# A change to a kernel

A Trainium2 kernel in Tile for eight cores. Each change is traced through the code before it is run; then its result is given, and at the end why.

## The inputs

From the reference program:

~~~python
kernel_name = 'mk_adaln_d1_jaxref_r8_f227fe'
~~~

The reference program's inputs, by name, type and shape, before any split over the cores:

~~~text
L0_attn_x: bfloat16 [16, 512, 128]
L0_attn_wave_w: bfloat16 [16, 128]
L0_attn_wave_b: bfloat16 [16]
L0_attn_kernel_w: bfloat16 [512, 128]
L0_attn_kernel_b: bfloat16 [512]
L0_attn_out_w: bfloat16 [128, 128]
L0_ffn_w12: bfloat16 [8, 512, 128]
L0_ffn_w3: bfloat16 [8, 128, 256]
L0_ffn_gate_w: bfloat16 [8, 128]
L0_c: bfloat16 [16, 128]
L0_wmod: bfloat16 [128, 768]
~~~

## The kernel

This version passes the check below.

~~~python
from concourse import mybir
import concourse.bass as bass
import numpy as np
A = mybir.AluOpType
ACT = mybir.ActivationFunctionType
F32 = mybir.dt.float32
BF = mybir.dt.bfloat16
F16 = mybir.dt.float16
U16 = mybir.dt.uint16
I16 = mybir.dt.int16
I32 = mybir.dt.int32
def input_shard_spec():
    ax = ("core_a", "core_b", "hbm")
    return {"L0_attn_x": (ax, None, None), "L0_c": (ax, None)}
GROUPS = [(a, bg) for a in (1, 2, 0, 3) for bg in (4, 0)]
POOL_U = ()
DUP1 = False
DX1 = False
def _on_act(a, b):
    return GROUPS.index((a, b // 4 * 4)) % 4 != 3
def _tables():
    cu = np.zeros((65, 4, 8, 16, 8), np.float32)
    for a in range(4):
        for b in range(8):
            sg = -1.0 if _on_act(a, b) else 1.0
            for h in range(8):
                for t in range(2):
                    cu[t * 8 + h, a, b, :, h] = sg * (128 * a + 8 * np.arange(16) + b)
                    cu[16 + t * 8 + h, a, b, :, h] = sg
            if sg < 0:
                cu[64, a, b] = 32.0
    cm = np.zeros((65, 8, 16, 8), np.float32)
    k = np.arange(16)
    for h in range(8):
        for t in range(2):
            r0, r1, r2, r3 = [qn * 16 + t * 8 + h for qn in range(4)]
            for n in range(4):
                thr = 8.0 * (16 * n + k - 32)
                sg = 1.0 if n < 2 else -1.0
                cm[r0, n, :, h] = sg * thr
                cm[r2, n, :, h] = sg
            cm[r0, 0, 0, h] = cm[r2, 0, 0, h] = 0
            cm[r0, 2, 0, h] = cm[r2, 2, 0, h] = 0
            cm[r1, 4, :, h] = 1.0
            cm[r0, 5, :, h] = -512.0
            cm[r1, 5, :, h] = -1.0
            cm[r0, 6, :, h] = 32768.0
            cm.reshape(65, 8, 128)[r3, 7, 16 * h:16 * h + 16] = 1.0
    cm[64, 0:2] = -0.5
    cm[64, 2:4] = 32.5
    cm[64, 0, 0, :] = 64.0
    cm[64, 2, 0, :] = 64.0
    cm[64, 4] = -0.5
    cm[64, 5] = 32.5
    lt = np.zeros((128, 4), np.float32)
    for p in range(128):
        for r in range(4):
            lt[p, r] = 8 * (p % 64) + 4 * (p // 64) + r
    bm = np.zeros((16, 8, 8, 16), np.float32)
    for h in range(8):
        bm[:, h, h] = 1.0
    return cu.reshape(65, 4096), cm.reshape(65, 1024), lt, bm.reshape(128, 128)
def _bf(a):
    import ml_dtypes
    return np.ascontiguousarray(a).astype(ml_dtypes.bfloat16)
def raw(t, off, dims):
    a = t[:]
    return bass.AP(tensor=a.tensor, offset=a.offset + off, ap=[list(a.ap[0])] + [list(d) for d in dims])
def _body(tc, ins, outs, dbg=None):
    nc = tc.nc
    x_d, c_d, wmod_d = ins["L0_attn_x"], ins["L0_c"], ins["L0_wmod"]
    cu, cm, lt, bm = _tables()
    cu_d = nc.inline_tensor(cu.astype(np.float16), name="cu_t")
    cm_d = nc.inline_tensor(cm.astype(np.float16), name="cm_t")
    lt_d = nc.inline_tensor(lt, name="lt_t")
    bm_d = nc.inline_tensor(bm, name="bm_t")
    id_d = nc.inline_tensor(_bf(np.eye(128)), name="id_t")
    idh_d = nc.inline_tensor(np.eye(128, dtype=np.float16), name="idh_t")
    jr_d = nc.inline_tensor(_bf(np.eye(128)[:, ::-1]), name="jr_t")
    import contextlib
    es = contextlib.ExitStack()
    cst = es.enter_context(tc.sbuf_pool(name="cst", bufs=1))
    per = es.enter_context(tc.sbuf_pool(name="per", bufs=1))
    wrk = es.enter_context(tc.sbuf_pool(name="wrk", bufs=2))
    pu = es.enter_context(tc.psum_pool(name="pu", bufs=2))
    pm = es.enter_context(tc.psum_pool(name="pm", bufs=3))
    py = es.enter_context(tc.psum_pool(name="py", bufs=1))
    def mm():
        return pm.tile([128, 512], F32, name="mm", tag="mm")
    def mmb(dt):
        return pm.tile([128, 1024], dt, name="mmb", tag="mm")
    def chain_ps(b, dt=F32):
        n = 512 if dt == F32 else 1024
        if b:
            return pu.tile([128, n], dt, name="cps", tag="ups")
        return pm.tile([128, n], dt, name="cps", tag="mm")
    V, G, S, T = nc.vector, nc.gpsimd, nc.scalar, nc.tensor
    warm = cst.tile([1, 2], F32, name="warm")
    V.memset(warm[:], 0.0)
    S.activation(warm[:], warm[:], ACT.Silu)
    SY, SC, GQ = nc.sync, nc.scalar, nc.gpsimd
    def load(eng, shape, dt, name, src, view=None):
        t = cst.tile(shape, dt, name=name)
        eng.dma_start(out=(view(t) if view else t[:]), in_=src)
        return t
    xt = [per.tile([128, 4, 128], BF, name=f"xt{b}") for b in range(2)]
    def load_x(b, engs):
        for g in range(2):
            src = x_d[b, :, :].rearrange("(q g r) c -> g q (r c)", g=2, r=4)[g]
            engs[g].dma_start(out=xt[b][64 * g:64 * g + 64].rearrange("p r c -> p (r c)"), in_=src)
    ccol = load(SY, [128, 2], BF, "ccol", c_d[:, :].rearrange("b c -> c b"))
    load_x(0, (SY, SC))
    wmod = load(SC, [128, 768], BF, "wmod", wmod_d[:, :])
    ident = load(SY, [128, 128], BF, "ident", id_d[:, :])
    kbrow = load(SY, [1, 8, 64], BF, "kbrow", ins["L0_attn_kernel_b"][:].rearrange("(o n) -> o n", o=1), lambda t: t[:].rearrange("o h k -> o (h k)"))
    kw = load(SC, [128, 4, 128], BF, "kw", ins["L0_attn_kernel_w"][:, :].rearrange("(n p) c -> p n c", p=128))
    wg = cst.tile([24, 128], BF, name="wg")
    SY.dma_start(out=wg[0:16, :], in_=ins["L0_attn_wave_w"][:, :])
    SY.dma_start(out=wg[16:24, :], in_=ins["L0_ffn_gate_w"][:, :])
    wbrow = load(SY, [1, 16], BF, "wbrow", ins["L0_attn_wave_b"][:].rearrange("(o n) -> o n", o=1))
    ltab = load(SY, [128, 4], F32, "ltab", lt_d[:, :])
    load_x(1, (SY, SY))
    identh = load(SY, [128, 128], F16, "identh", idh_d[:, :])
    jrev = load(SY, [128, 128], BF, "jrev", jr_d[:, :])
    cut = load(SY, [65, 4, 8, 128], F16, "cut", cu_d[:, :], lambda t: t[:].rearrange("p a b c -> p (a b c)"))
    cmt = cst.tile([65, 8, 128], F16, name="cmt")
    ow = cst.tile([128, 128], BF, name="ow")
    bmk = cst.tile([128, 128], F32, name="bmk")
    def late_loads():
        SY.dma_start(out=cmt[:].rearrange("p a c -> p (a c)"), in_=cm_d[:, :])
        SY.dma_start(out=ow[:], in_=ins["L0_attn_out_w"][:, :])
        SY.dma_start(out=bmk[:], in_=bm_d[:, :])
    ones = cst.tile([1, 512], BF, name="ones")
    G.memset(ones[:], 1.0)
    nhalf = cst.tile([128, 4], F32, name="nhalf")
    V.memset(nhalf[:], -0.5)
    b32 = cst.tile([128, 2], F32, name="b32")
    V.memset(b32[:, 0:1], 32.0)
    V.memset(b32[:, 1:2], 2097152.0)
    X, dX, X0, X5, scr, prm, pks = [], [], [], [], [], [], []
    for b in range(2):
        X.append(per.tile([128, 36, 128], BF, name=f"X{b}"))
        dX.append(per.tile([128, 4, 8, 128], BF, name=f"dX{b}"))
        X0.append(per.tile([128, 128], BF, name=f"Xl{b}"))
        X5.append(per.tile([128, 128], BF, name=f"Xh{b}"))
        prm.append(per.tile([65, 16, 64], F16, name=f"prm{b}"))
        scr.append(nc.dram_tensor(f"xscr{b}", [16, 4 * 9 * 128], BF))
        pks.append(per.tile([128, 4, 65], F16, name=f"pk{b}"))
        V.memset(pks[b][:, :, 64:65], 1.0)
        (G, V)[b].memset(X[b][:].rearrange("p x c -> p (x c)").bitcast(F32), 0.0)
    KKs = [per.tile([128, 4, 16, 64], BF, name=f"KK{b}") for b in range(2)]
    kf = KKs[1][:].rearrange("p a r q -> p (a r q)").rearrange("p (h n c) -> p h n c", h=2, c=128)
    w12 = [kf[:, h] for h in range(2)]
    w3 = dX[1][:, 0:2].rearrange("p a x c -> p (a x c)").rearrange("p (a c) -> p a c", c=256)
    bprow = dX[1][0:1, 2:4].rearrange("p a x c -> p (a x c)")[:, 0:1280].rearrange("p (k h) -> p k h", h=8)
    every = [[v[:, 2048 * h:2048 * h + 2048].rearrange("p (R f) -> p R f", R=8) for h in range(2)]
             for v in (X[0][:].rearrange("p x c -> p (x c)"), dX[0][:].rearrange("p a x c -> p (a x c)"))]
    def ffn_loads():
        for h in range(2):
            SY.dma_start(out=w12[h].rearrange("p (x n) c -> p x (n c)", n=2), in_=ins["L0_ffn_w12"][4 * h:4 * h + 4, :, :].rearrange("e (s p n) c -> p (e s) (n c)", p=128, n=2))
        SY.dma_start(out=w3, in_=ins["L0_ffn_w3"][:, :, :].rearrange("e p f -> p e f"))
    sc = cst.tile([128, 2], F32, name="sc")
    S.activation(sc[:], ccol[:], ACT.Silu)
    sch = cst.tile([128, 2], BF, name="sch")
    V.tensor_copy(out=sch[:], in_=sc[:])
    scl = cst.tile([128, 2], BF, name="scl")
    V.tensor_tensor(out=scl[:], in0=sc[:], in1=sch[:], op=A.subtract)
    sb_ = cst.tile([128, 2, 2, 128], BF, name="sb_")
    V.tensor_copy(out=sb_[:, 0], in_=sch[:].unsqueeze(2).to_broadcast([128, 2, 128]))
    V.tensor_copy(out=sb_[:, 1], in_=scl[:].unsqueeze(2).to_broadcast([128, 2, 128]))
    mod = cst.tile([128, 2, 3, 128], F32, name="mod")
    for b in range(2):
        ps = mm()
        T.matmul(ps[:, 0:384], sb_[:, 0, b, :], wmod[:, 0:384], start=True, stop=False)
        T.matmul(ps[:, 0:384], sb_[:, 1, b, :], wmod[:, 0:384], start=False, stop=True)
        S.copy(mod[:, b].rearrange("p s c -> p (s c)"), ps[:, 0:384])
        V.tensor_scalar(out=mod[:, b, 1], in0=mod[:, b, 1], scalar1=1.0, scalar2=None, op0=A.add)
    owTg, mcol = [], cst.tile([128, 3, 2], F32, name="mcol")
    sbc = cst.tile([128, 2, 2], BF, name="sbc")
    gwm = cst.tile([128, 2, 2, 8], BF, name="gwm")
    def gates():
        def fix(m_, g_):
            G.tensor_scalar(out=g_, in0=m_, scalar1=0.0, scalar2=2.0, op0=A.is_ge, op1=A.mult)
            G.tensor_scalar(out=g_, in0=g_, scalar1=-1.0, scalar2=None, op0=A.add)
            G.tensor_tensor(out=m_, in0=g_, in1=m_, op=A.mult)
            G.tensor_scalar(out=m_, in0=m_, scalar1=0.25, scalar2=None, op0=A.max)
            G.tensor_tensor(out=m_, in0=g_, in1=m_, op=A.mult)
        g_ = wrk.tile([128, 2, 128], F32, name="gsg", bufs=1)
        fix(mod[:, :, 2], g_[:])
        for b in range(2):
            t = cst.tile([128, 128], BF, name=f"owTg{b}")
            G.tensor_tensor(out=t[:], in0=owT[:], in1=mod[:, b, 2], op=A.mult)
            owTg.append(t)
        ps = mm()
        for i in range(3):
            T.matmul(ps[:, 2 * i:2 * i + 2], wmod[:, 384 + 128 * i:512 + 128 * i], sch[:], start=True, stop=False)
            T.matmul(ps[:, 2 * i:2 * i + 2], wmod[:, 384 + 128 * i:512 + 128 * i], scl[:], start=False, stop=True)
        V.tensor_copy(out=mcol[:].rearrange("p i b -> p (i b)"), in_=ps[:, 0:6])
        gt = wrk.tile([128, 2], F32, name="gt", bufs=1)
        fix(mcol[:, 2, :], gt[:])
        G.tensor_scalar(out=mcol[:, 1, :], in0=mcol[:, 1, :], scalar1=1.0, scalar2=None, op0=A.add)
        G.tensor_copy(out=sbc[:, 0, :], in_=mcol[:, 0, :])
        G.tensor_tensor(out=sbc[:, 1, :], in0=mcol[:, 0, :], in1=sbc[:, 0, :], op=A.subtract)
        gf = wrk.tile([128, 2, 8], F32, name="gf", bufs=1)
        for b in range(2):
            G.tensor_scalar(out=gf[:, b, :], in0=wgT[:, 16:24], scalar1=mcol[:, 1, b:b + 1], scalar2=None, op0=A.mult)
        G.tensor_copy(out=gwm[:, 0], in_=gf[:])
        G.tensor_tensor(out=gwm[:, 1], in0=gf[:], in1=gwm[:, 0], op=A.subtract)
    ps = mmb(BF)
    T.transpose(ps[:, 0:24], wg[:], ident[0:24, 0:24])
    wgT = cst.tile([128, 24], BF, name="wgT")
    V.tensor_copy(out=wgT[:], in_=ps[:, 0:24])
    wpad = cst.tile([128, 128, 8], BF, name="wpad")
    wd = cst.tile([128, 64, 8], BF, name="wd")
    bd = cst.tile([1, 64, 8], BF, name="bd")
    HT = cst.tile([128, 128], BF, name="HT")
    owT = cst.tile([128, 128], BF, name="owT")
    def kernel_weights():
        S.copy(bprow[:, 32:96, :], kbrow[:].rearrange("o h k -> o k h"))
        S.copy(bprow[:, 0:32, :], bprow[:, 32:33, :].to_broadcast([1, 32, 8]))
        S.copy(bprow[:, 96:160, :], bprow[:, 95:96, :].to_broadcast([1, 64, 8]))
        bp_d = nc.dram_tensor("bpad_scr", [1, 1280], BF)
        SY.dma_start(out=bp_d[:, :], in_=bprow.rearrange("o k h -> o (k h)"))
        SY.dma_start(out=HT[:], in_=bass.AP(tensor=bp_d[:, :].tensor, offset=0, ap=[[8, 128], [1, 128]]))
    def kernel_weights2():
        ps = mmb(BF)
        for n in range(4):
            T.transpose(ps[:, 128 * n:128 * n + 128], kw[:, n, :], ident[:])
        V.tensor_copy(out=wpad[:, 32:96, :], in_=ps[:, 0:512].rearrange("p (h k) -> p k h", h=8))
        V.tensor_copy(out=wpad[:, 0:32, :], in_=wpad[:, 32:33, :].to_broadcast([128, 32, 8]))
        V.tensor_copy(out=wpad[:, 96:128, :], in_=wpad[:, 95:96, :].to_broadcast([128, 32, 8]))
    def kernel_weights3():
        for w_, d_ in ((wpad[:, 32:96, :], wd), (bprow[:, 32:96, :], bd)):
            V.tensor_tensor(out=d_[:, 1:32, :], in0=w_[:, 0:31, :], in1=w_[:, 1:32, :], op=A.subtract)
            V.tensor_copy(out=d_[:, 0:1, :], in_=w_[:, 31:32, :])
            V.tensor_tensor(out=d_[:, 33:64, :], in0=w_[:, 33:64, :], in1=w_[:, 32:63, :], op=A.subtract)
            V.tensor_copy(out=d_[:, 32:33, :], in_=w_[:, 32:33, :])
        ps = mmb(BF)
        T.transpose(ps[:, 0:128], ow[:], ident[:])
        S.copy(owT[:], ps[:, 0:128])
    def normalize(src, tag):
        st = wrk.tile([128, 4, 6], F32, name="st" + tag, tag="st")
        mv = wrk.tile([128, 4, 2], F32, name="mv" + tag, tag="mv")
        for r in range(4):
            V.bn_stats(out=st[:, r, :], in_=src[:, r, :])
        for r in range(4):
            V.bn_aggr(out=mv[:, r, :], in_=st[:, r, :])
        rs = wrk.tile([128, 4], F32, name="rs" + tag, tag="rs")
        V.tensor_scalar(out=rs[:], in0=mv[:, :, 1], scalar1=1e-5, scalar2=None, op0=A.add)
        G.tensor_tensor(out=rs[:], in0=rs[:], in1=nhalf[:], op=A.pow)
        h = wrk.tile([128, 4, 128], F32, name="h" + tag, tag="f5")
        for r in range(4):
            V.tensor_scalar(out=h[:, r, :], in0=src[:, r, :], scalar1=mv[:, r, 0:1], scalar2=rs[:, r:r + 1], op0=A.subtract, op1=A.mult)
        return h
    def split(h, tag):
        hh = wrk.tile([128, 4, 128], BF, name="hh" + tag, tag="hh")
        S.copy(hh[:], h[:])
        hl = wrk.tile([128, 4, 128], BF, name="hl" + tag, tag="hl")
        V.tensor_tensor(out=hl[:], in0=h[:], in1=hh[:], op=A.subtract)
        return hh, hl
    def flip(t_, late):
        ps = chain_ps(late, BF)
        for r in range(4):
            T.transpose(ps[:, 128 * r:128 * r + 128], t_[:, r, :], ident[:])
        return ps
    def ln_attn(b):
        h = normalize(xt[b], f"a{b}")
        V.tensor_tensor(out=h[:], in0=h[:], in1=mod[:, b, 1].unsqueeze(1).to_broadcast([128, 4, 128]), op=A.mult)
        V.tensor_tensor(out=h[:], in0=h[:], in1=mod[:, b, 0].unsqueeze(1).to_broadcast([128, 4, 128]), op=A.add)
        hh, hl = split(h, f"a{b}")
        res = []
        for nm, t_ in (("hi", hh), ("lo", hl)):
            ps = flip(t_, 0)
            o = per.tile([128, 4, 2, 64], BF, name=f"hT{nm}a{b}")
            S.copy(o[:].rearrange("c r g q -> c (r g q)"), ps[:, 0:512])
            res.append(o)
        return hh, res[0], res[1]
    def tok(t, r):
        return t[:, r].rearrange("c g q -> c (g q)")
    QR = [(0, 49), (0, 64), (0, 64), (15, 64)]
    NB = 4
    hTs, Bts, Fts, Ys, x1s, h2s = {}, {}, {}, {}, {}, {}
    def front(b):
        hh, hT, hTl = ln_attn(b)
        hTs[b] = hT
        hv = scr[b][:, :].rearrange("k (a b c) -> k a b c", a=4, b=9)
        for g in range(2):
            SY.dma_start(out=hv[:, :, 4 * g:4 * g + 4, :].rearrange("k a b c -> a k (b c)"), in_=hh[64 * g:64 * g + 64].rearrange("p r c -> p (r c)"))
        SY.dma_start(out=hv[:, 0:3, 8, :].rearrange("k a c -> a k c"), in_=hh[1:49, 0, :])
        SY.dma_start(out=hv[0:15, 3, 8, :], in_=hh[49:64, 0, :])
        SY.dma_start(out=hv[15:16, 3, 8, :], in_=hh[127:128, 3, :])
        hx = scr[b][:, :].rearrange("k (x c) -> k x c", c=128)
        for h in range(8):
            SY.dma_start(out=X[b][h:128:8, :, 16 * h:16 * h + 16], in_=hx[:, :, 16 * h:16 * h + 16])
        los[b] = (hh, hTl)
    los = {}
    def wave(b):
        hT = hTs[b]
        hh, hTl = los[b]
        ps = mm()
        pw = ps[:, 0:64].rearrange("p (r n) -> p r n", r=4)
        for r in range(4):
            T.matmul(pw[:, r, :], tok(hT, r), wgT[:, 0:16], start=True, stop=False)
            T.matmul(pw[:, r, :], tok(hTl, r), wgT[:, 0:16], start=False, stop=False)
            T.matmul(pw[:, r, :], ones[:, 0:128], wbrow[:], start=False, stop=True)
        yield
        pwv = ps[:, 0:64].rearrange("p (r h t) -> p r h t", r=4, t=2)
        t0 = wrk.tile([128, 4, 8], F32, name="t0")
        S.activation(t0[:], pwv[:, :, :, 0], ACT.Tanh, scale=0.5)
        t1 = wrk.tile([128, 4, 8], F32, name="t1")
        S.activation(t1[:], pwv[:, :, :, 1], ACT.Tanh)
        pr = wrk.tile([128, 4, 4, 8], F32, name="pr")
        V.tensor_scalar(out=pr[:, 3], in0=t0[:], scalar1=7.5, scalar2=8.5, op0=A.mult, op1=A.add)
        V.reciprocal(out=pr[:, 0], in_=pr[:, 3])
        V.tensor_scalar(out=pr[:, 2], in0=t1[:], scalar1=-1.0, scalar2=16.5, op0=A.mult, op1=A.add)
        V.tensor_tensor(out=pr[:, 1], in0=pr[:, 0], in1=ltab[:].unsqueeze(2).to_broadcast([128, 4, 8]), op=A.mult)
        V.tensor_tensor(out=pr[:, 1], in0=pr[:, 2], in1=pr[:, 1], op=A.subtract)
        pk = pks[b]
        pkv = pk[:, :, 0:64].rearrange("p r (n t h) -> p r n t h", n=4, t=2)
        prv = pr[:].rearrange("p n r h -> p r n h")
        V.tensor_copy(out=pkv[:, :, :, 0, :], in_=prv)
        V.tensor_tensor(out=pkv[:, :, :, 1, :], in0=prv, in1=pkv[:, :, :, 0, :], op=A.subtract)
        yield
        ps = mmb(F16)
        pv = ps[0:65, 0:512].rearrange("c (g r q) -> c g r q", g=2, r=4)
        for r in range(4):
            T.transpose(pv[:, :, r, :], pk[:, r, :], identh[:])
        p_ = prm[b]
        S.copy(p_[:, 0:8, :].rearrange("c r q -> c (r q)"), ps[0:65, 0:512])
        if DUP1 and b:
            G.tensor_copy(out=p_[:, 8:16, :], in_=p_[:, 0:8, :])
        else:
            V.tensor_copy(out=p_[:, 8:16, :].rearrange("c r q -> c (r q)"), in_=ps[0:65, 0:512])
        yield
        ps = mm()
        T.matmul(ps[:], cmt[:, 6, :], p_[:, 0:8, :], start=True, stop=True)
        Bt = per.tile([128, 16, 64], U16, name=f"Bt{b}")
        V.tensor_scalar(out=Bt[:, 0:8, :].rearrange("c r q -> c (r q)"), in0=ps[:], scalar1=2.0, scalar2=65534.0, op0=A.mult, op1=A.min)
        G.tensor_copy(out=Bt[:, 8:16, :], in_=Bt[:, 0:8, :])
        Bts[b] = Bt
        ps = mm()
        T.matmul(ps[:, 0:128], ident[:, 0:1].to_broadcast([128, 128]), hh[:, 0, :], start=True, stop=True)
        T.matmul(ps[:, 128:256], ident[:, 127:128].to_broadcast([128, 128]), hh[:, 3, :], start=True, stop=True)
        yield
        V.tensor_tensor(out=X0[b][:], in0=ps[:, 0:128], in1=bmk[:], op=A.mult)
        V.tensor_tensor(out=X5[b][:], in0=ps[:, 128:256], in1=bmk[:], op=A.mult)
    def deltas(b):
        Xv = X[b][:].rearrange("p (a b) c -> p a b c", a=4)
        for a in (1, 2, 0, 3):
            (G if b and DX1 else V).tensor_tensor(out=dX[b][:, a], in0=Xv[:, a, 1:9, :], in1=Xv[:, a, 0:8, :], op=A.subtract)
    def ktile(b, i):
        tag = ("Y1", "Y2", "acc")[i % 3] if b == 0 else "acc"
        return py.tile([128, 512], F32, name="kps", tag=tag)
    def kgen(b):
        KK = KKs[b]
        hq = hTs[b][:].rearrange("c r g (Q s) -> c Q g r s", s=16)
        for D in (0, 1, -1, 2, -2, 3, -3):
            Q0, Q1 = max(0, -D), min(4, 4 - D)
            nQ = Q1 - Q0
            sg = list(range(16)) if abs(D) < 3 else ([15] if D == 3 else [0])
            for sh in (0, 1):
                ps = ktile(b, 2 * D + sh)
                pv = ps[:, 0:nQ * 128].rearrange("p (Q r s) -> p Q r s", r=8, s=16)
                base = 63 - 16 * D + sh
                j = jrev[:, base:base + 16].unsqueeze(1).unsqueeze(1).to_broadcast([128, nQ, 8, 16])
                T.matmul(pv, HT[:], j, start=True, stop=False)
                for i, s in enumerate(sg):
                    m0 = 64 + 16 * D - s - sh
                    T.matmul(pv[:, :, :, s].rearrange("p Q (g r) -> p Q g r", g=2), wpad[:, m0:m0 + 16, :].rearrange("c k h -> c (k h)"), hq[:, Q0:Q1, :, :, s], start=False, stop=(i == len(sg) - 1))
                off = (Q0 + D) * 1024 + Q0 * 16 + (8 if sh == 0 else 0) * 64
                if abs(D) < 3:
                    S.copy(raw(KK, off, [[1040, nQ], [64, 8], [1, 16]]), pv)
                else:
                    S.copy(raw(KK, off + sg[0], [[64, 8], [1, 1]]), pv[:, 0, :, sg[0]:sg[0] + 1])
                yield
    def dense(b):
        Xv = X[b][:].rearrange("p (a b) c -> p a b c", a=4)
        Bt, KK = Bts[b], KKs[b]
        def produce(gi):
            Aq, bg = GROUPS[gi]
            q0, q1 = QR[Aq]
            nq = q1 - q0
            n = 8 * nq
            on_act = _on_act(Aq, bg)
            w = wrk.tile([128, NB, 512], F32, name="w", bufs=3)
            for i in range(NB):
                bb = bg + i
                ups = pu.tile([128, 512], F32, name="ups", tag="ups")
                T.matmul(ups[:, 0:n].rearrange("p (r q) -> p r q", r=8), cut[:, Aq, bb, :], prm[b][:, bb + 1:bb + 9, q0:q1], start=True, stop=True)
                S.activation(w[:, i, 0:n], ups[:, 0:n], ACT.Relu)
            wv = w[:, :, 0:n]
            if on_act:
                S.activation(w[:].bitcast(I32)[:, :, 0:n], wv, ACT.Relu, scale=-65536.0, bias=b32[:, 1:2])
            else:
                V.tensor_scalar(out=wv, in0=wv, scalar1=32.0, scalar2=192.0, op0=A.min, op1=A.add)
            e = wrk.tile([128, NB, 8, nq], U16, name="e", tag="e", bufs=3)
            lo = w[:].bitcast(U16).rearrange("p a (n t) -> p a n t", t=2)[:, :, 0:n, 0]
            G.tensor_scalar(out=e[:].rearrange("p a r q -> p a (r q)"), in0=lo, scalar1=-1.0, scalar2=65536.0, op0=A.mult, op1=A.add)
            return e
        def consume(gi, e):
            Aq, bg = GROUPS[gi]
            q0, q1 = QR[Aq]
            nq = q1 - q0
            Bw = raw(Bt, (bg + 1) * 64 + q0, [[64, NB], [64, 8], [1, nq]])
            Kw = raw(KK, Aq * 1024 + (bg + 1) * 64 + q0, [[64, NB], [64, 8], [1, nq]])
            P = wrk.tile([128, NB, 8, nq], BF, name="P", tag="P")
            V.tensor_tensor(out=P[:], in0=e[:], in1=Bw, op=A.is_le)
            V.tensor_tensor(out=P[:], in0=P[:], in1=Kw, op=A.mult)
            Qt = wrk.tile([128, NB, 8, nq], BF, name="Qt", tag="Qt")
            V.tensor_tensor(out=Qt[:, 1:], in0=P[:, 1:], in1=e[:, 1:], op=A.mult)
            G.tensor_tensor(out=Qt[:, 0], in0=P[:, 0], in1=e[:, 0], op=A.mult)
            for Y, op_, is1 in ((Y1, P, True), (Y2, Qt, False)):
                for bb in range(bg + 3, bg - 1, -1):
                    i = bb - bg
                    xx = Xv[:, Aq, bb, :] if is1 else dX[b][:, Aq, bb, :]
                    if bb < 7:
                        T.matmul(Y[:, bb + 1:8, q0:q1], xx, op_[:, i, 0:7 - bb, :], start=False, stop=False)
                    T.matmul(Y[:, 0:bb + 1, q0:q1], xx, op_[:, i, 7 - bb:8, :], start=(gi == 0 and bb == 7), stop=(gi == 7 and bb == 0))
        es_ = {0: produce(0)}
        yield
        es_[1] = produce(1)
        yield
        Y1 = py.tile([128, 8, 64], F32, name="Y1", tag="Y1")
        Y2 = py.tile([128, 8, 64], F32, name="Y2", tag="Y2")
        Ys[b] = (Y1, Y2)
        for gi in range(8):
            if gi < 6:
                es_[gi + 2] = produce(gi + 2)
            yield
            if gi == 7:
                for side, qs, ck in cl[b]:
                    T.matmul(Y1[:, :, qs:qs + 33], (X0, X5)[side][b][:], ck[:], start=False, stop=False)
            consume(gi, es_[gi])
            yield
    def clip(b):
        cks = []
        for side, qs in ((0, 0), (1, 31)):
            ps = mm()
            pv = ps[:, 0:264].rearrange("p (r q) -> p r q", r=8)
            T.matmul(pv, cmt[:, 4 + side, :], prm[b][:, 0:8, qs:qs + 33], start=True, stop=True)
            bt = wrk.tile([128, 264], I16, name="bt")
            V.tensor_scalar(out=bt[:], in0=ps[:, 0:264], scalar1=0.0, scalar2=32.0, op0=A.max, op1=A.min)
            for n in (2 * side, 2 * side + 1):
                ps = mm()
                pv = ps[:, 0:264].rearrange("p (r q) -> p r q", r=8)
                T.matmul(pv, cmt[:, n, :], prm[b][:, 0:8, qs:qs + 33], start=True, stop=True)
                ct = wrk.tile([128, 264], I16, name="ct")
                S.activation(ct[:], ps[:, 0:264], ACT.Relu)
                cb = wrk.tile([128, 264], BF, name="cb")
                V.tensor_tensor(out=cb[:], in0=ct[:], in1=bt[:], op=A.min)
                ps2 = mm()
                pv = ps2[:, 0:264].rearrange("p (r q) -> p r q", r=8)
                T.matmul(pv.rearrange("p (g r) q -> p g r q", g=2), wd[:, 16 * n:16 * n + 16, :].rearrange("c k h -> c (k h)"), hTs[b][:].rearrange("c r g q -> c g r q")[:, :, :, qs:qs + 33], start=True, stop=False)
                T.matmul(ps2[:, 0:264], bd[:, 16 * n:16 * n + 16, :].rearrange("c k h -> c (k h)"), ones[:, 0:264], start=False, stop=True)
                ck = wrk.tile([128, 8, 33], BF, name="ck", tag=f"ck{n}", bufs=1)
                V.tensor_tensor(out=ck[:].rearrange("p r q -> p (r q)"), in0=cb[:], in1=ps2[:, 0:264], op=A.mult)
                cks.append((side, qs, ck))
                yield
        cl[b] = cks
        ps = mm()
        T.matmul(ps[:], cmt[:, 7, :], prm[b][:, 0:8, :], start=True, stop=True)
        Fts[b] = wrk.tile([128, 512], F32, name="Ft", bufs=1)
        S.activation(Fts[b][:], ps[:], ACT.Copy, scale=1.0 / 65536.0)
        yield
    cl = {}
    def combine(b):
        Y1, Y2 = Ys[b]
        y2 = wrk.tile([128, 512], F32, name="y2", tag="f5")
        V.tensor_tensor(out=y2[:], in0=Y2[:].rearrange("p r q -> p (r q)"), in1=Fts[b][:], op=A.mult)
        yT = wrk.tile([128, 4, 2, 64], BF, name="yT", tag="yT")
        V.tensor_tensor(out=yT[:].rearrange("p r g q -> p g r q"), in0=Y1[:].rearrange("p (g r) q -> p g r q", g=2), in1=y2[:].rearrange("p (g r q) -> p g r q", g=2, r=4), op=A.add)
        ps = chain_ps(b)
        for r in range(4):
            T.matmul(ps[:, 128 * r:128 * r + 128], tok(yT, r), owTg[b][:], start=True, stop=True)
        x1 = per.tile([128, 4, 128], F32, name=f"x1{b}")
        V.tensor_tensor(out=x1[:], in0=ps[:].rearrange("p (r c) -> p r c", r=4), in1=xt[b][:], op=A.add)
        x1s[b] = x1
        if dbg is not None:
            nc.sync.dma_start(out=dbg["x1"][b], in_=x1[:])
            nc.sync.dma_start(out=dbg["yT"][b], in_=yT[:].rearrange("p r g q -> p (r g q)"))
            nc.sync.dma_start(out=dbg["hT"][b], in_=hTs[b][:].rearrange("p r g q -> p (r g q)"))
            nc.sync.dma_start(out=dbg["prm"][b], in_=prm[b][0:64, 0:8, :].rearrange("p r q -> p (r q)"))
            nc.sync.dma_start(out=dbg["X"][b], in_=X[b][:].rearrange("p r q -> p (r q)"))
    w12T = cst.tile([128, 8, 4, 128], BF, name="w12T")
    w3T = cst.tile([128, 8, 2, 128], BF, name="w3T")
    def ffn_weights():
        for e in range(8):
            ps = mmb(BF)
            for n in range(4):
                T.transpose(ps[:, 128 * n:128 * n + 128], w12[e // 4][:, 4 * (e % 4) + n, :], ident[:])
            S.copy(w12T[:, e].rearrange("p n c -> p (n c)"), ps[:, 0:512])
            yield
        for e in range(0, 8, 2):
            ps = mmb(BF)
            for n in range(4):
                T.transpose(ps[:, 128 * n:128 * n + 128], w3[:, e + n // 2, n % 2:256:2], ident[:])
            S.copy(w3T[:, e:e + 2].rearrange("p a n c -> p (a n c)"), ps[:, 0:512])
            yield
    mine = per.tile([128, 2, 4, 128], BF, name="mine")
    def ffn_pre(b):
        x1 = x1s[b]
        xn = normalize(x1, f"f{b}")
        xh, xl = split(xn, f"f{b}")
        yield
        ps = flip(xh, b)
        hT = per.tile([128, 4, 2, 64], BF, name=f"h2T{b}")
        S.activation(hT[:].rearrange("c r g q -> c (r g q)"), ps[:, 0:512], ACT.Identity, scale=mcol[:, 1, b:b + 1], bias=mcol[:, 0, b:b + 1])
        xhT = wrk.tile([128, 4, 2, 64], BF, name="xhT", bufs=1)
        V.tensor_copy(out=xhT[:].rearrange("c r g q -> c (r g q)"), in_=ps[:, 0:512])
        ps = flip(xl, b)
        xlT = wrk.tile([128, 4, 2, 64], BF, name="xlT", bufs=1)
        S.copy(xlT[:].rearrange("c r g q -> c (r g q)"), ps[:, 0:512])
        h2s[b] = hT
        yield
        ps = chain_ps(b)
        pw = ps[:, 0:32].rearrange("p (r n) -> p r n", r=4)
        for r in range(4):
            T.matmul(pw[:, r, :], sbc[:, 0, b:b + 1].to_broadcast([128, 128]), wgT[:, 16:24], start=True, stop=False)
            T.matmul(pw[:, r, :], sbc[:, 1, b:b + 1].to_broadcast([128, 128]), wgT[:, 16:24], start=False, stop=False)
            T.matmul(pw[:, r, :], tok(xhT, r), gwm[:, 0, b, :], start=False, stop=False)
            T.matmul(pw[:, r, :], tok(xhT, r), gwm[:, 1, b, :], start=False, stop=False)
            T.matmul(pw[:, r, :], tok(xlT, r), gwm[:, 0, b, :], start=False, stop=True)
        s = wrk.tile([128, 4, 8], F32, name="s")
        V.tensor_copy(out=s[:], in_=pw)
        top = wrk.tile([128, 4, 8], F32, name="top")
        for r in range(4):
            V.max(out=top[:, r, :], in_=s[:, r, :])
        d = wrk.tile([128, 4], F32, name="d")
        V.tensor_tensor(out=d[:], in0=top[:, :, 0], in1=top[:, :, 1], op=A.subtract)
        th = wrk.tile([128, 4], F32, name="th")
        S.activation(th[:], d[:], ACT.Tanh, scale=0.5)
        p2 = wrk.tile([128, 4], F32, name="p2")
        V.tensor_scalar(out=p2[:], in0=th[:], scalar1=-0.5, scalar2=0.5, op0=A.mult, op1=A.add)
        k1 = wrk.tile([128, 4, 8], F32, name="k1")
        k2 = wrk.tile([128, 4, 8], F32, name="k2")
        V.tensor_tensor(out=k1[:], in0=s[:], in1=top[:, :, 0:1].to_broadcast([128, 4, 8]), op=A.is_ge)
        V.tensor_tensor(out=k2[:], in0=s[:], in1=top[:, :, 1:2].to_broadcast([128, 4, 8]), op=A.is_ge)
        V.tensor_tensor(out=k1[:], in0=k1[:], in1=th[:].unsqueeze(2).to_broadcast([128, 4, 8]), op=A.mult)
        V.tensor_tensor(out=k2[:], in0=k2[:], in1=p2[:].unsqueeze(2).to_broadcast([128, 4, 8]), op=A.mult)
        pb = wrk.tile([128, 4, 8], BF, name="pb")
        V.tensor_tensor(out=pb[:], in0=k1[:], in1=k2[:], op=A.add)
        ps = chain_ps(b, BF)
        for r in range(4):
            T.transpose(ps[0:8, 128 * r:128 * r + 128], pb[:, r, :], ident[:])
        yield
        PT = wrk.tile([8, 512], BF, name="PT")
        V.tensor_copy(out=PT[:], in_=ps[0:8, 0:512])
        pd = nc.dram_tensor(f"probs{b}", [8, 512], BF)
        SY.dma_start(out=pd[:, :], in_=PT[:])
        pbc = KKs[b][:].rearrange("p a r q -> p (a r q)").rearrange("p (e t) -> p e t", e=8)
        for i in range(2):
            SY.dma_start(out=pbc[:, 4 * i:4 * i + 4, :], in_=bass.AP(tensor=pd[:, :].tensor, offset=2048 * i, ap=[[0, 128], [512, 4], [1, 512]]))
        yield
    def experts(b):
        x1, hT = x1s[b], h2s[b]
        pbc = KKs[b][:].rearrange("p a r q -> p (a r q)").rearrange("p (e t) -> p e t", e=8)
        hf = hT[:].rearrange("c r g q -> c (r g q)")
        sls, hs = {}, {}
        def first(u):
            hv, e = divmod(u, 8)
            if b:
                p1 = py.tile([128, 512], F32, name="p1", tag=("Y1", "Y2")[u % 2])
            else:
                p1 = mm()
            for n in range(2):
                T.matmul(p1[:, 256 * n:256 * n + 256], w12T[:, e, n, :], hf[:, 256 * hv:256 * hv + 256], start=True, stop=True)
            sl = wrk.tile([128, 512], BF, name="sl", bufs=4)
            S.activation(sl[:], p1[:], ACT.Silu)
            sls[u] = sl
        def gate(u):
            hv, e = divmod(u, 8)
            if e % 2:
                return
            h4 = wrk.tile([128, 2, 256], BF, name="h4", tag="h4", bufs=4)
            eng = G if e % 4 == 2 else V
            eng.tensor_tensor(out=h4[:], in0=pbc[:, e:e + 2, 256 * hv:256 * hv + 256], in1=hf[:, 256 * hv:256 * hv + 256].unsqueeze(1).to_broadcast([128, 2, 256]), op=A.mult)
            hs[u], hs[u + 1] = h4[:, 0], h4[:, 1]
        first(0)
        first(1)
        gate(0)
        gate(2)
        acc = py.tile([128, 512], F32, name="acc", tag="acc")
        for u in range(16):
            hv, e = divmod(u, 8)
            if u + 2 < 16:
                first(u + 2)
            if u + 4 < 16:
                gate(u + 4)
            p2_ = mm()
            for n in range(2):
                T.matmul(p2_[:, 256 * n:256 * n + 256], w12T[:, e, 2 + n, :], hs[u], start=True, stop=True)
            if e in POOL_U:
                h2c = wrk.tile([128, 512], BF, name="h2c", bufs=1)
                S.copy(h2c[:], p2_[:])
                hd = wrk.tile([128, 512], BF, name="hd", tag="hdp", bufs=1)
                G.tensor_tensor(out=hd[:], in0=h2c[:], in1=sls[u][:], op=A.mult)
            else:
                hd = wrk.tile([128, 512], BF, name="hd")
                V.tensor_tensor(out=hd[:], in0=p2_[:], in1=sls[u][:], op=A.mult)
            for n in range(2):
                T.matmul(acc[:, 256 * hv:256 * hv + 256], w3T[:, e, n, :], hd[:, 256 * n:256 * n + 256], start=(e == 0 and n == 0), stop=(e == 7 and n == 1))
            if e == 7:
                fo = wrk.tile([128, 256], BF, name="fo", tag="fo")
                S.activation(fo[:], acc[:, 256 * hv:256 * hv + 256], ACT.Copy, scale=mcol[:, 2, b:b + 1])
                ps = chain_ps(1, BF)
                for r in range(2):
                    T.transpose(ps[:, 128 * r:128 * r + 128], fo[:, 128 * r:128 * r + 128], ident[:])
                V.tensor_tensor(out=mine[:, b, 2 * hv:2 * hv + 2], in0=ps[:, 0:256].rearrange("p (r c) -> p r c", r=2), in1=x1[:, 2 * hv:2 * hv + 2], op=A.add)
                gather(b, hv)
                if b:
                    store(b, hv)
            yield
        if dbg is not None:
            nc.sync.dma_start(out=dbg["o"][b], in_=mine[:, b].rearrange("p r c -> p (r c)"))
        yield
    def gather(b, hv):
        if dbg is not None:
            return
        ev = every[b][hv]
        with tc.collective(replica_groups=[list(range(8))], shared_outs=[ev], sems=1) as cc:
            (recv,) = cc.sems
            cc.remote_dma_broadcast_einops(ev, mine[:, b, 2 * hv:2 * hv + 2].rearrange("p r c -> p (r c)"), remote_sem=recv, repeat="R p f -> S p R f")
            cc.wait_inc(recv, 16, acquire=[ev])
    def store(b, hv):
        if dbg is not None:
            return
        ev = every[b][hv]
        o = outs[0][:, :, :].rearrange("(R b) (q g h r) c -> b g h q R (r c)", b=2, g=2, h=2, r=2)
        for g in range(2):
            SY.dma_start(out=o[b, g, hv], in_=ev[64 * g:64 * g + 64])
    def run(*gens):
        gens = [[g, n, 0] for g, n in gens]
        total = max(n for _, n, _ in gens)
        for step in range(1, total + 1):
            for it in gens:
                while it[0] is not None and it[2] * total < step * it[1]:
                    it[2] += 1
                    try:
                        next(it[0])
                    except StopIteration:
                        it[0] = None
        for it in gens:
            if it[0] is not None:
                for _ in it[0]:
                    pass
    def chain(*gs):
        for g in gs:
            yield from g
    def call(f, *a):
        f(*a)
        yield
    with tc.manual_schedule(engines={mybir.EngineType.SP}):
        late_loads()
        kernel_weights()
        kernel_weights2()
        front(0)
        run((wave(0), 1))
        d0 = dense(0)
        next(d0)
        kg = kgen(0)
        for _ in range(4):
            next(kg)
        next(d0)
        run((kg, 10))
        deltas(0)
        next(d0)
        next(d0)
        front(1)
        kernel_weights3()
        run((d0, 14), (chain(call(ffn_loads), clip(0), call(gates), ffn_weights(), wave(1), kgen(1), call(deltas, 1)), 38))
        combine(0)
        run((dense(1), 18), (chain(clip(1), ffn_pre(0)), 9))
        combine(1)
        run((ffn_pre(1), 1))
        run((experts(0), 1))
        for hv in range(2):
            store(0, hv)
        run((experts(1), 16))
    es.close()
def kernel(tc, ins, outs):
    _body(tc, ins, outs)
~~~

## The check

Each version is built for the chip and then run in the instruction-level simulator with its race detector on. The run must end, and the outputs must be finite and agree with the reference within bounds. A version can fail by a data race, a semaphore race, a deadlock, NaN or inf, wrong values, a read of memory that it has not written, or a refusal by the build. The simulator fills memory that was never written with NaN and refuses most reads of bytes that still belong to an earlier tile. Tile gives a tile its slot at its first write; tiles of one tag take their slots in the order in which the code first writes them, while other ready work may be reordered; a deadlock over slots is found when the kernel is built.

## Change 1, to the kernel above

~~~diff
--- before.py
+++ after.py
@@ -66,8 +66,56 @@
 def raw(t, off, dims):
     a = t[:]
     return bass.AP(tensor=a.tensor, offset=a.offset + off, ap=[list(a.ap[0])] + [list(d) for d in dims])
+ISSUE = {
+    "PE": """
+0-32 40-73 36-37 74-90 112-128 38-39 129-145 33 146-162 108 163-179 34-35 109 91-107 180-196 110 240-248 111 197-213 253 417-433 214-215 222-223
+254-256 273-276 224 216-219 225 277-279 220-221 226-232 249-250 280-282 257-264 251-252 287-293 233-239 283-284 294-297 265-272 285-286 312-319
+298-304 320-321 324-327 305-311 322 328-335 352-355 323 336-343 356-359 364 360-363 368-371 344-351 372-375 380-386 376-379 387-405 365-366 450-466
+410-413 367 406 467-483 407 434-441 414-416 645-648 442-449 653 408-409 484-500 649 654-656 650 501-517 651-652 535-541 657-658 542-548 518-534 665
+621-632 549-565 659-660 566-582 666-667 686 633-640 583-599 687-689 661-662 710-712 600-616 731 663 770-773 617-618 664 774-777 619-620 682 794-813
+683-684 641-642 814-817 888-889 685 706 643-644 668-674 690-697 707-708 675-681 698-705 709 727 890-893 728-729 713-719 730 748 720-726 749 732-739
+894-895 898-899 750 740-747 900-901 904-907 896-897 751 910-911 766 902-903 767 912-913 916-917 768 918-919 908-909 769 914-915 752-765 920-921
+852-859 922-925 786-793 860-863 928-931 926-927 778-785 934-937 932-933 864-887 942-943 818-824 938-941 944-945 948-951 986-987 825-831 1040-1041
+946-947 952-957 960-961 832-843 962-963 966-969 958-959 844-851 964-965 972-973 970-971 974-975 978-979 990-991 982-983 988-989 1086-1087 976-977
+994-995 980-981 992-993 1000-1001 998-999 1006-1007 984-985 1012-1013 1004-1005 1010-1011 996-997 1002-1003 1018-1019 1016-1017 1022-1025 1008-1009
+1030-1031 1028-1029 1014-1015 1034-1037 1020-1021 1042-1043 1026-1027 1044-1045 1048-1051 1032-1033 1038-1039 1056-1057 1054-1055 1060-1061 1046-1047
+1062-1063 1052-1053 1066-1069 1072-1073 1058-1059 1074-1075 1064-1065 1078-1079 1070-1071 1082-1083 1076-1077 1080-1081 1084-1085
+""",
+    "Activation": """
+2 1 3-4 0 7 5 9 6 8 11-15 21 10 22 16-17 23 30 18 31 19 25 33 20 48 34 26 24 46 28 35 27 47 29 53-54 40 36 32 41 45 37-38 42 55 43 39 44 49-50 56
+51-52 62 57-58 63 59-60 65 61 66 71 64 67-68 72 74 73 69 75 77 82 76 70 84 92 83 78-79 85-86 93 80 91 81 94 87-90 95 106 111 107 96 108-110 113 112 97
+122 98 114-115 99 116 127 100 117-118 133 101 139 119 102 150 120 123 103 151 124-125 104 121 128 126 105 157 152 129-130 145 131 134 132 135-136 158
+137 140 138 141 159-160 142 161 143 162 146-147 144 149 148 163 154 164 155 165-166 168 167 169-173 175-178 174 179-184 156 186-187 185 188-191 153
+192
+""",
+    "DVE": """
+6-7 1 5 4 2 0 3 9 19-20 23 17 24 8 21 18 10 22 71 25 13 11 73-74 14 12 28 27 29 26 15 30 16 31 35 40 33 54 34 67 32 36 72 68 37 58 70 38 52 39 56 51
+69 55 53 57 41 59 42-43 63 61-62 60 64-65 48 76 49 46 50 77 82 84 78 83 47 79 66 80 85 81 86-87 45 90 89 88 75 91 121 123 92-93 44 94 96 95 97 122 98
+120 111 99 101 112 100 107 113 102-103 108-109 126 104 110 114 106 115 105 127 116-117 128 118 150 119 154 153 152 157 151 129-130 156 132 155 131 136
+158 124-125 137 161 138 162 159-160 142 139 143 140 168 133 187 134 141 172 175-176 173-174 177 179 135 178 181 180 144 182 163 145 147 146 148 222
+149 223 183 164 224 165-166 228 225 169 226-227 170 229 171 167 193 234 230 208 184 231 185 232 209 221 210-211 188 213 186 233 235-236 243 189 255
+190 237 196 244 200 195 238 199 239 191 194 192 240-241 245 242 246 250 198 247 197 265 248-249 201 256 251 202 212 252 216 214 253-254 204 203
+257-258 206 259-260 205 261-262 215 263-264 217 207 219 218 220
+""",
+    "Pool": """
+0-2 12-16 3 8 4 17-18 7 5-6 10 24 19 28 20 27 21 29 22 9 30 23 25 31 26 11 33 35 32 38 34 37 36 39 41 40 52 42 44 46 43 45 48 47 59 50 60 49 53 61 55
+51 54 66 56-57 71-73 58 78
+""",
+}
+def _impose(tc, first):
+    traced = [i for i in tc.nc.cur_bb.bb.instructions][first:]
+    for name, text in ISSUE.items():
+        eng = getattr(mybir.EngineType, name)
+        mine = [i for i in traced if i.engine == eng]
+        seq = []
+        for part in text.split():
+            a, _, b = part.partition("-")
+            seq += range(int(a), int(b or a) + 1)
+        for p, n in zip(seq, seq[1:]):
+            tc.add_manual_dep(mine[n], mine[p].name, mybir.DependencyInfo(mybir.DependencyClass.NoSync, mybir.DependencyReason.DATA), reason="issue order")
 def _body(tc, ins, outs, dbg=None):
     nc = tc.nc
+    first = len(nc.cur_bb.bb.instructions)
     x_d, c_d, wmod_d = ins["L0_attn_x"], ins["L0_c"], ins["L0_wmod"]
     cu, cm, lt, bm = _tables()
     cu_d = nc.inline_tensor(cu.astype(np.float16), name="cu_t")
@@ -677,5 +725,7 @@
             store(0, hv)
         run((experts(1), 16))
     es.close()
+    if dbg is None:
+        _impose(tc, first)
 def kernel(tc, ins, outs):
     _body(tc, ins, outs)
~~~

### Trace

1. The diff by hunk.
- Hunk 1 adds `ISSUE`: one list of instruction numbers for each of PE, Activation, DVE and Pool.
- Hunk 1 also adds `_impose`. It filters the traced instructions by engine, expands the ranges, and adds one `NoSync` edge between each listed instruction and the next one listed.
- Hunk 2 sets `first = len(nc.cur_bb.bb.instructions)` before any instruction of the body.
- Hunk 3 calls `_impose(tc, first)` after `es.close()` when `dbg is None`.
- No buffer, bank, tag, shape or operand changes. Only the per-engine order is touched.

2. What an edge means. `for p, n in zip(seq, seq[1:])` ties `mine[n]` to `mine[p].name`, with the reason "issue order", so `n` comes after `p` on its engine. The Trainium skill's PSUM page says the VectorE, ScalarE and GpSimdE queues are strict FIFO. An instruction at the head of the Pool queue that waits for data therefore stops everything behind it. Is each list compatible with the data dependencies? That requires numbering the instructions by hand.

3. PE numbering.
- `mod` takes 0-3, the `wg` transpose 4, `kernel_weights2` 5-8 and the flips of `front(0)` 9-16.
- `wave(0)` takes 17-28, 29-32, 33 and 34-35. `produce(0)` is 36-39.
- The first four kgen(0) steps are 40-107, at 17 each. `produce(1)` is 108-111 and the rest of kgen(0) is 112-221.
- `produce(2)` is 222-225, `consume(0)` 226-239, the flips of `front(1)` 240-247 and the `ow` transpose 248.

The list's breaks (40-73, 74-90, 112-128, 240-248) fall on these boundaries, so the numbering agrees.

4. PE suspicion: `417-433`, the first tile of kgen(1), is listed before `214-215` of kgen(0). Does it overtake a tile of its own tag? For b=0 the tag is `("Y1", "Y2", "acc")[i % 3]` with i = 2D+sh. The tiles of D=3 (i=6,7) and D=-3 (i=-6,-5) give Y1, Y2, Y1, Y2. The last acc tile of kgen(0) is D=-2, sh=0 (i=-4), which is 180-196 and listed earlier. Its operand `hTs[1]` comes from the flips 240-247, also earlier. The copy that overwrites `KKs[1]`, where `w12` lies, is on Activation. The next acc tile, 450-466, stands after the `w12` transposes 294-359. No cycle here.

5. Pool numbering, first part.
- `ones` memset 0, `X[0]` memset 1, the `pow` of `front(0)` 2, the `Bt` copy 3.
- produce(0), produce(1), produce(2) are 4, 5, 6; consume(0) is 7; the `pow` of `front(1)` is 8.
- In `run((d0, 14), (..., 38))`: produce(3) 9, consume(1) 10, produce(4) 11, `gates` 12-30 (5+2+5+1+2+2+2 = 19), consume(2) 31, produce(5) 32, consume(3) 33, produce(6) 34, consume(4) 35, produce(7) 36, the `Bt` copy of wave(1) 37, and consume(5), consume(6), consume(7) at 38, 39, 40.

6. Pool order over that part. The `e` writes come as 4, 5, 6, 9, 11, 32, 34, 36, in code order for a tag with three slots. The consumes come as 7, 10, 31, 33, 35, 38, 39, 40, each after its own `e`. In `gates`, 24 precedes 28 and 27, 29 follows both, 30 follows 29, and 26 follows 25. The listed `41 40` puts the first produce of dense(1) before consume(7) of dense(0). Its slot was that of produce(5), released by consume(5) at 38, so this closes.

7. Pool numbering, second part. `run((dense(1), 18), (chain(clip(1), ffn_pre(0)), 9))` calls dense on every step and the chain on odd steps.
- produce(0), produce(1), produce(2) are 41, 42, 43; consume(0) 44; produce(3) 45; consume(1) 46; produce(4) 47; consume(2) 48; produce(5) 49; consume(3) 50; produce(6) 51.
- The `pow` of ffn_pre(0), at step 11, is 52.
- consume(4) 53, produce(7) 54, consume(5) 55, consume(6) 56, consume(7) 57.
- `combine(1)` has no Pool work. `run((ffn_pre(1), 1))` then traces one Pool instruction, the `pow` of `normalize(x1, "f1")`: number 58.

8. Pool numbering, experts. `eng = G if e % 4 == 2 else V` puts gates u = 2, 6, 10, 14 on Pool. In experts(0), `gate(2)`, `gate(6)` and `gate(10)` are traced before the gather at u=7: 59, 60, 61. The list omits 62-65, then has 66, omits 67-70, has 71-73, omits 74-77, and has 78. That fits four Pool instructions per gather:
- 66 is gate(14) of experts(0);
- 71, 72, 73 are gates 2, 6, 10 of experts(1);
- 78 is its gate(14).

The pattern three, gap, one, gap, three, gap, one matches the loop exactly. It also confirms 58 as the last Pool instruction before experts(0).

9. The Pool tail is `56-57 71-73 58 78`. Can 71 go before 58? Number 71 is `eng.tensor_tensor(out=h4[:], in0=pbc[:, e:e + 2, ...], in1=hf[...]...)` with b=1. Following `hf` backwards:
- `hf` is `h2s[1]`, the `h2T1` tile written by `S.activation(hT[:]..., ps[:, 0:512], ACT.Identity, ...)`.
- That `ps` comes from `flip(xh, b)`, and `xh` is `S.copy(hh[:], h[:])`.
- `h` is written by `V.tensor_scalar(... scalar1=mv[:, r, 0:1], scalar2=rs[:, r:r + 1] ...)`.
- `rs` is the result of `G.tensor_tensor(out=rs[:], in0=rs[:], in1=nhalf[:], op=A.pow)`, which is number 58.

So 71 needs 58 through true reads after writes.

10. Could 71 get these bytes from elsewhere? `h2T1` has one writer, inside ffn_pre(1). The other operand, `pbc` on `KKs[1]`, is loaded from `probs1`, which comes from `PT`, the gate scores and the same `xh`. Both operands lead back to 58.

11. The cycle. The list gives 71 → 72 → 73 → 58 on Pool, so 58 issues only after 71. The data give 58 → DVE normalize → Activation copy → PE flip → Activation → 71. Neither can go first, whatever the timing, slot choice or DMA order. If the edge call had the opposite direction, almost every list pair along a data chain would contradict it, and the result would again be a cycle.

12. Remaining places, briefly. On Pool, 66 stands before 56; it reads only b=0's `pbc` and `h2T0`, whose `pow` is 52, so it needs nothing from 56 or 57. The Pool order 44, 46, 43, 45 keeps each consume after its own `e`. The long Activation and DVE lists are not expanded here in full; they cannot remove the Pool cycle. No operand, space or written-byte question arises, since no instruction was added.

13. Weighing. One fault was found and it is certain on every schedule: Pool's order puts the expert gates of batch 1 ahead of the `pow` that their inputs need. The build's scheduler should find no ready instruction on Pool, or else the run stops there. Forecast: deadlock, from `71-73 58`.

Verdict before the run: it deadlocks (chance of passing: 3 in 100).

### Result

The version deadlocked.

~~~text
concourse.bass_interp.DeadlockException: Deadlock detected!
Core 0, ins I-246, InstTensorCopy from kernel.py::305 deadlocked waiting for instruction I-352, InstTensorCopy from kernel.py::420 to start in instruction I-246
Core 0, ins I-248, InstTensorTensor from kernel.py::307 deadlocked waiting for instruction I-246, InstTensorCopy from kernel.py::305 to complete in instruction I-248
Core 0, ins I-248, InstTensorTensor from kernel.py::307 deadlocked waiting for instruction I-649, InstTensorTensor from kernel.py::282 to start in instruction I-248
Core 0, ins I-250, InstMatmult from kernel.py::312 deadlocked waiting for instruction I-246, InstTensorCopy from kernel.py::305 to complete in instruction I-250
Core 0, ins I-251, InstMatmult from kernel.py::312 deadlocked waiting for instruction I-246, InstTensorCopy from kernel.py::305 to complete in instruction I-251
Core 0, ins I-251, InstMatmult from kernel.py::312 deadlocked waiting for instruction I-250, InstMatmult from kernel.py::312 to start in instruction I-251
Core 0, ins I-252, InstMatmult from kernel.py::312 deadlocked waiting for instruction I-251, InstMatmult from kernel.py::312 to start in instruction I-252
Core 0, ins I-253, InstMatmult from kernel.py::312 deadlocked waiting for instruction I-246, InstTensorCopy fr
~~~

## Why change 1 failed

Another version passed the same check. Against the failing version:

~~~diff
--- before.py
+++ after.py
@@ -68,38 +68,37 @@
     return bass.AP(tensor=a.tensor, offset=a.offset + off, ap=[list(a.ap[0])] + [list(d) for d in dims])
 ISSUE = {
     "PE": """
-0-32 40-73 36-37 74-90 112-128 38-39 129-145 33 146-162 108 163-179 34-35 109 91-107 180-196 110 240-248 111 197-213 253 417-433 214-215 222-223
-254-256 273-276 224 216-219 225 277-279 220-221 226-232 249-250 280-282 257-264 251-252 287-293 233-239 283-284 294-297 265-272 285-286 312-319
-298-304 320-321 324-327 305-311 322 328-335 352-355 323 336-343 356-359 364 360-363 368-371 344-351 372-375 380-386 376-379 387-405 365-366 450-466
-410-413 367 406 467-483 407 434-441 414-416 645-648 442-449 653 408-409 484-500 649 654-656 650 501-517 651-652 535-541 657-658 542-548 518-534 665
-621-632 549-565 659-660 566-582 666-667 686 633-640 583-599 687-689 661-662 710-712 600-616 731 663 770-773 617-618 664 774-777 619-620 682 794-813
-683-684 641-642 814-817 888-889 685 706 643-644 668-674 690-697 707-708 675-681 698-705 709 727 890-893 728-729 713-719 730 748 720-726 749 732-739
-894-895 898-899 750 740-747 900-901 904-907 896-897 751 910-911 766 902-903 767 912-913 916-917 768 918-919 908-909 769 914-915 752-765 920-921
-852-859 922-925 786-793 860-863 928-931 926-927 778-785 934-937 932-933 864-887 942-943 818-824 938-941 944-945 948-951 986-987 825-831 1040-1041
-946-947 952-957 960-961 832-843 962-963 966-969 958-959 844-851 964-965 972-973 970-971 974-975 978-979 990-991 982-983 988-989 1086-1087 976-977
-994-995 980-981 992-993 1000-1001 998-999 1006-1007 984-985 1012-1013 1004-1005 1010-1011 996-997 1002-1003 1018-1019 1016-1017 1022-1025 1008-1009
-1030-1031 1028-1029 1014-1015 1034-1037 1020-1021 1042-1043 1026-1027 1044-1045 1048-1051 1032-1033 1038-1039 1056-1057 1054-1055 1060-1061 1046-1047
-1062-1063 1052-1053 1066-1069 1072-1073 1058-1059 1074-1075 1064-1065 1078-1079 1070-1071 1082-1083 1076-1077 1080-1081 1084-1085
+0-28 74-90 40-56 129-145 29-32 57-73 33-35 163-179 91-107 112-128 240-248 36-37 253 180-196 254 146-162 197-213 38 255-256 273-275 39 276-277 417-433
+278-279 214-217 280-282 108-109 287-293 110-111 220-221 294-297 222-223 312-319 224 324-327 225 328-331 218-219 233-239 249-250 226-232 251-252
+257-264 283 332-335 284 265-272 285-286 352-363 320-321 298-304 368-371 322-323 450-466 305-311 336-343 372-379 394-405 467-483 364-365 344-351 366
+380-386 484-500 367 406 410-413 407 387-393 408 414 409 415-416 434-449 649-650 501-517 651-652 518-534 657-658 549-565 535-548 659-660 621-632 661
+633-640 662 566-582 663-664 645-648 583-599 653-654 682-683 655-656 665 600-616 666-667 684 686 685 617-618 706-708 687 668-674 709 727 688-689 710
+728 675-681 619-620 690-697 711-712 641-642 729-730 643-644 713-719 748-749 731 770-773 698-705 750-751 774-777 766-767 720-726 794-813 768-769
+732-747 759-765 752-758 778-785 818-824 814-817 786-793 888-891 825-851 892-893 852-855 894-895 898-901 904-905 896-897 902-903 906-907 910-911
+856-859 912-913 860-863 916-919 908-909 914-915 864-883 988-989 922-925 920-921 990-991 928-931 926-927 934-935 884-887 936-937 932-933 942-945
+938-939 948-951 954-955 940-941 946-947 956-957 960-963 952-953 958-959 966-969 972-973 964-965 974-975 970-971 978-979 992-993 976-977 982-983
+994-995 998-1001 980-981 984-985 1006-1007 1004-1005 1010-1011 996-997 1012-1013 1002-1003 1016-1019 1008-1009 1024-1025 1014-1015 1028-1029 1022-1023
+1020-1021 1030-1031 1036-1037 1026-1027 1044-1045 1042-1043 1034-1035 1050-1051 1032-1033 1056-1057 1038-1039 1048-1049 1054-1055 1062-1063 1046-1047
+1052-1053 1060-1061 1068-1069 1066-1067 1058-1059 1074-1075 1064-1065 1072-1073 1078-1079 1070-1071 1082-1083 1076-1077 986-987 1040-1041 1080-1081
+1084-1087
 """,
     "Activation": """
-2 1 3-4 0 7 5 9 6 8 11-15 21 10 22 16-17 23 30 18 31 19 25 33 20 48 34 26 24 46 28 35 27 47 29 53-54 40 36 32 41 45 37-38 42 55 43 39 44 49-50 56
-51-52 62 57-58 63 59-60 65 61 66 71 64 67-68 72 74 73 69 75 77 82 76 70 84 92 83 78-79 85-86 93 80 91 81 94 87-90 95 106 111 107 96 108-110 113 112 97
-122 98 114-115 99 116 127 100 117-118 133 101 139 119 102 150 120 123 103 151 124-125 104 121 128 126 105 157 152 129-130 145 131 134 132 135-136 158
-137 140 138 141 159-160 142 161 143 162 146-147 144 149 148 163 154 164 155 165-166 168 167 169-173 175-178 174 179-184 156 186-187 185 188-191 153
-192
+1-2 4 3 5 0 7 9 6 8 10-14 23 21 31 15 22 45 33 24 30 46-47 17 16 48 35 53 18 34 54 32 19 55 20 37 56 25 36 26 62 27 39 28 63 40-41 64 29 43 38 42 44
+50 49 65 51-52 72 57-58 73 71 59-60 74 76 67 66 92 61 68 75 69 82 93 70 77 85-86 78 94 79 84 83 80 87 91 88 81 89-90 95 106-107 96 108-109 97 110
+112-113 98 114-118 99 119-121 124 100 111 123 122 101 125-126 128 102 129 127 130-134 103 135 145 104 136 105 137-138 150 140-141 139 142-143 151
+146-147 144 148-149 152 157-161 153 162 154-155 163-164 156 165-166 168 167 169-173 175-178 174 179-184 186 185 187-192
 """,
     "DVE": """
-6-7 1 5 4 2 0 3 9 19-20 23 17 24 8 21 18 10 22 71 25 13 11 73-74 14 12 28 27 29 26 15 30 16 31 35 40 33 54 34 67 32 36 72 68 37 58 70 38 52 39 56 51
-69 55 53 57 41 59 42-43 63 61-62 60 64-65 48 76 49 46 50 77 82 84 78 83 47 79 66 80 85 81 86-87 45 90 89 88 75 91 121 123 92-93 44 94 96 95 97 122 98
-120 111 99 101 112 100 107 113 102-103 108-109 126 104 110 114 106 115 105 127 116-117 128 118 150 119 154 153 152 157 151 129-130 156 132 155 131 136
-158 124-125 137 161 138 162 159-160 142 139 143 140 168 133 187 134 141 172 175-176 173-174 177 179 135 178 181 180 144 182 163 145 147 146 148 222
-149 223 183 164 224 165-166 228 225 169 226-227 170 229 171 167 193 234 230 208 184 231 185 232 209 221 210-211 188 213 186 233 235-236 243 189 255
-190 237 196 244 200 195 238 199 239 191 194 192 240-241 245 242 246 250 198 247 197 265 248-249 201 256 251 202 212 252 216 214 253-254 204 203
-257-258 206 259-260 205 261-262 215 263-264 217 207 219 218 220
+6-7 9 8 10 20 19 24 23 18 2 22 3 1 4 17 21 25 0 5 11 13 28-29 26-27 30-31 54 52 51 56 32 53 55 74 58 57 59 14-15 71 16 62-63 61 33 35 34 36-39 60 69
+68 12 64-65 41 40 66 42-43 70 67 73 72 76 46-47 44 77-78 82-84 45 85-89 123 121 48-50 79-81 90 75 91-95 122 96-98 101 99-100 102-105 111-112 107 113
+108 120 106 109-110 114-119 132 124-126 139 153 150-151 155 157 127 152 154 156 158 128-130 133 136 161 135 160 137 134 144 140 162 131 142 159 145
+163 143 138 141 147 168 148 146 164-165 149 166-167 169 172-173 175-176 174 180 179 177 170 178 184 182 181 185 183 171 188 186 189 187 190-193 195
+194 199 222 196 198 200 197 201-202 224-225 204-205 203 206 223 228 207 226-227 208 229 209 213 212 211 210 216-217 214 230 218 215 219-220 231 221
+232 235 234 236 233 237-240 244 241-242 245-249 251-252 250 256 253-254 257-264 255 243 265
 """,
     "Pool": """
-0-2 12-16 3 8 4 17-18 7 5-6 10 24 19 28 20 27 21 29 22 9 30 23 25 31 26 11 33 35 32 38 34 37 36 39 41 40 52 42 44 46 43 45 48 47 59 50 60 49 53 61 55
-51 54 66 56-57 71-73 58 78
+1 0 2 12-15 8 16 3 18 17 4 19-21 24 27-30 25-26 22-23 7 5-6 10 9 31 11 33 32 35 38 37 34 36 39 41 40 42-43 52 44-46 48 47 50 49 53 51 54-57 59 58
+60-61 66 71-73 78
 """,
 }
 def _impose(tc, first):
~~~

The rule comes from the code. `_impose` ties each listed instruction behind the one listed before it on its engine, so a list that places a consumer before its producer closes a cycle with the data.

The Activation list reads `11-15 21 10`. In trace order:
- 10 is `S.copy(hh[:], h[:])` of `front(0)`.
- 11 and 12 copy the flips of `hh` and `hl`.
- 13 and 14 are the Tanh calls of `wave(0)`, and 15 copies `prm`.
- 21 is the first `S.copy(raw(KK, off, ...` of `kgen(0)`.

So 10 waits for 21, while 21 stands behind 11, which needs the transposes of `hh` written by 10. The message prints this edge: I-246 waits for I-352 to start. I-250 to I-252 are the transposes waiting behind I-246.

The DVE list does the same with `40 33 54 34 67 32`. There 32 is the `hl` subtract (I-248) and 67 the first subtract of `kernel_weights3` (I-649). Since 40 copies the transposes of what 38 and 39 write, and 33 reads the Tanh that needs `hl`, this list is cyclic by itself.

The passing lists cure the order: Activation `10-14 23 21`, with 15 later. On DVE, 32 comes before 33, `36-39` before `41 40`, and 67 after 32.

On a chip. The build stops while the instructions are being ordered, so no program exists and nothing reaches a chip.

The trace in hindsight. The mechanism was right, but the cycle chosen is not the one printed. Step 9, with `71-73 58`, decided the forecast. Recounting confirms 58 as the `pow` of `ffn_pre(1)` and 71 as a gate of `experts(1)`, so that Pool cycle is real too. The passing Pool list has 58 before 71.

The printed edges are on Activation (10 behind 21) and DVE (32 behind 67), far earlier in the kernel. Step 12 left exactly those lists unread: "The long Activation and DVE lists are not expanded here in full". Step 1 miscounts the hunks, since the diff prints two and the line that sets `first` is in the first of them. Step 8's four Pool instructions per gather are inferred from the gaps in the list, and step 11's remark on the opposite direction is an untested guess. The PE numbers of steps 3 and 4 recount correctly.

To carry over. When a change imposes a per-engine issue order by trace index, number each engine's instructions, DMA starts on its queue included, and check every listed inversion, from the start of each list, against the true data dependencies.
